# Deeper gather prefetch for the first expert tiles, per-batch top-2 selection, and an earlier second routing group

A Trainium2 kernel in raw Bass, reviewed for correctness before it was run.

## The reference

~~~python
import numpy as np
import jax
import jax.numpy as jnp
def _softmax(x, axis=-1):
    return jax.nn.softmax(x, axis=axis)
def _gelu(x):
    return jax.nn.gelu(x, approximate=True)
def _silu(x):
    return jax.nn.silu(x)
def _sigmoid(x):
    return jax.nn.sigmoid(x)
def _layernorm(x, axis=-1, eps=1e-05):
    m = jnp.mean(x, axis=axis, keepdims=True)
    v = jnp.var(x, axis=axis, keepdims=True)
    return (x - m) / jnp.sqrt(v + eps)
def _scatter_add(tgt, idx, src, axis=0):
    return tgt.at[idx].add(src)
def _segment_sum(src, seg, n):
    return jax.ops.segment_sum(src, seg, n)
kernel_name = 'mk_decoder_preln_d1_seqx_r4_b50ccf'
def setup_inputs(seed: int=0):
    np.random.seed(seed)
    _w = jnp.asarray
    def _rec_inputs():
        import jax
        import jax.numpy as jnp
        _rk = jax.random.key(seed)
        x = 0.0003765 + 1 * jax.random.normal(jax.random.fold_in(_rk, 1), (8, 256, 256), jnp.float32)
        _lenS = 256 - jax.random.randint(jax.random.fold_in(_rk, 7), (8,), 0, max(1, 256 // 4) + 1, jnp.int32)
        _lenS2 = 256 - jax.random.randint(jax.random.fold_in(_rk, 8), (8,), 0, max(1, 256 // 4) + 1, jnp.int32)
        _ctx_1024P = jax.random.normal(jax.random.fold_in(_rk, 11), (8, 16, 256), jnp.float32)
        _ctx_1024c = jax.random.dirichlet(jax.random.fold_in(_rk, 511), 0.3 * jnp.ones((16,), jnp.float32), (8, 256))
        _ctx_1024t = jnp.einsum('bsk,bkd->bsd', _ctx_1024c, _ctx_1024P)
        _ctx_1024t = _ctx_1024t * jax.lax.rsqrt(jnp.mean(jnp.square(_ctx_1024t)) + 1e-12) * 0.953939
        ctx_1024 = -0.000292821 + 1.00034 * (_ctx_1024t + 0.3 * jax.random.normal(jax.random.fold_in(_rk, 611), (8, 256, 256), jnp.float32))
        _validS = jnp.arange(256)[None, :] < _lenS[:, None]
        _validS2 = jnp.arange(256)[None, :] < _lenS2[:, None]
        _causal = jnp.tril(jnp.ones((256, 256), dtype=bool))
        mask_1x1xSxS2_ik0 = jnp.where(jnp.broadcast_to(_validS2[0:1, None, None, :], (1, 1, 256, 256)), 0, 1).astype(jnp.int32)
        return (x, ctx_1024, mask_1x1xSxS2_ik0)
    x, ctx_1024, mask_1x1xSxS2_ik0 = _rec_inputs()
    def _L0_attn_setup():
        import jax, jax.numpy as jnp
        import numpy as np
        B, S, D = (4, 512, 256)
        GAMMA = 1.0
        key = jax.random.key(seed)
        ks = jax.random.split(key, 9)
        scale = 1.0 / np.sqrt(D)
        return {'x': jax.random.normal(ks[0], (B, S, D), dtype=jnp.float32), 'Wq': jax.random.normal(ks[1], (D, D), dtype=jnp.float32) * scale, 'bq': jax.random.normal(ks[2], (D,), dtype=jnp.float32) * 0.01, 'Wk': jax.random.normal(ks[3], (D, D), dtype=jnp.float32) * scale, 'bk': jax.random.normal(ks[4], (D,), dtype=jnp.float32) * 0.01, 'Wv': jax.random.normal(ks[5], (D, D), dtype=jnp.float32) * scale, 'bv': jax.random.normal(ks[6], (D,), dtype=jnp.float32) * 0.01, 'Wo': jax.random.normal(ks[7], (D, D), dtype=jnp.float32) * scale, 'bo': jax.random.normal(ks[8], (D,), dtype=jnp.float32) * 0.01}
    _L0_attn_all = _L0_attn_setup()
    _L0_attn_in = {k: v for k, v in _L0_attn_all.items() if k in ('Wq', 'bq', 'Wk', 'bk', 'Wv', 'bv', 'Wo', 'bo')}
    del _L0_attn_all
    def _L0_xattn_setup():
        import jax, jax.numpy as jnp
        import numpy as np
        HEADS = 16
        key = jax.random.key(seed)
        ks = jax.random.split(key, 8)
        N, S, E = (2, 512, 256)
        scale = 1.0 / np.sqrt(E)
        inp = {'values': jax.random.normal(ks[0], (N, S, E), jnp.float32), 'keys': jax.random.normal(ks[1], (N, S, E), jnp.float32), 'query': jax.random.normal(ks[2], (N, S, E), jnp.float32), 'mask': jnp.tril(jnp.ones((1, 1, S, S), jnp.int32)), 'Wv': jax.random.normal(ks[3], (E, E), jnp.float32) * scale, 'bv': jnp.zeros((E,), jnp.float32), 'Wk': jax.random.normal(ks[4], (E, E), jnp.float32) * scale, 'bk': jnp.zeros((E,), jnp.float32), 'Wq': jax.random.normal(ks[5], (E, E), jnp.float32) * scale, 'bq': jnp.zeros((E,), jnp.float32), 'Wo': jax.random.normal(ks[6], (E, E), jnp.float32) * scale, 'bo': jnp.zeros((E,), jnp.float32)}
        return inp
    _L0_xattn_all = _L0_xattn_setup()
    _L0_xattn_in = {k: v for k, v in _L0_xattn_all.items() if k in ('Wv', 'bv', 'Wk', 'bk', 'Wq', 'bq', 'Wo', 'bo')}
    del _L0_xattn_all
    def _L0_ffn_setup():
        import jax, jax.numpy as jnp
        import numpy as np
        D_MODEL, D_FF, N_EXPERTS, TOP_K = (256, 1024, 8, 2)
        key = jax.random.key(seed)
        k0, k1, k2, k3 = jax.random.split(key, 4)
        x = jax.random.normal(k0, (2, 512, D_MODEL), dtype=jnp.float32)
        Wg = jax.random.normal(k1, (D_MODEL, N_EXPERTS), dtype=jnp.float32) * 0.02
        W1 = jax.random.normal(k2, (N_EXPERTS, D_MODEL, D_FF), dtype=jnp.float32) * 0.02
        b1 = jnp.zeros((N_EXPERTS, D_FF), dtype=jnp.float32)
        W2 = jax.random.normal(k3, (N_EXPERTS, D_FF, D_MODEL), dtype=jnp.float32) * 0.02
        b2 = jnp.zeros((N_EXPERTS, D_MODEL), dtype=jnp.float32)
        return {'x': x, 'Wg': Wg, 'W1': W1, 'b1': b1, 'W2': W2, 'b2': b2}
    _L0_ffn_all = _L0_ffn_setup()
    _L0_ffn_in = {k: v for k, v in _L0_ffn_all.items() if k in ('Wg', 'W1', 'b1', 'W2', 'b2')}
    del _L0_ffn_all
    return {'x': x, 'ctx_1024': ctx_1024, 'mask_1x1xSxS2_ik0': mask_1x1xSxS2_ik0, 'L0_attn_Wq': _L0_attn_in['Wq'], 'L0_attn_bq': _L0_attn_in['bq'], 'L0_attn_Wk': _L0_attn_in['Wk'], 'L0_attn_bk': _L0_attn_in['bk'], 'L0_attn_Wv': _L0_attn_in['Wv'], 'L0_attn_bv': _L0_attn_in['bv'], 'L0_attn_Wo': _L0_attn_in['Wo'], 'L0_attn_bo': _L0_attn_in['bo'], 'L0_xattn_Wv': _L0_xattn_in['Wv'], 'L0_xattn_bv': _L0_xattn_in['bv'], 'L0_xattn_Wk': _L0_xattn_in['Wk'], 'L0_xattn_bk': _L0_xattn_in['bk'], 'L0_xattn_Wq': _L0_xattn_in['Wq'], 'L0_xattn_bq': _L0_xattn_in['bq'], 'L0_xattn_Wo': _L0_xattn_in['Wo'], 'L0_xattn_bo': _L0_xattn_in['bo'], 'L0_ffn_Wg': _L0_ffn_in['Wg'], 'L0_ffn_W1': _L0_ffn_in['W1'], 'L0_ffn_b1': _L0_ffn_in['b1'], 'L0_ffn_W2': _L0_ffn_in['W2'], 'L0_ffn_b2': _L0_ffn_in['b2']}
def reference(x, ctx_1024, mask_1x1xSxS2_ik0, L0_attn_Wq, L0_attn_bq, L0_attn_Wk, L0_attn_bk, L0_attn_Wv, L0_attn_bv, L0_attn_Wo, L0_attn_bo, L0_xattn_Wv, L0_xattn_bv, L0_xattn_Wk, L0_xattn_bk, L0_xattn_Wq, L0_xattn_bq, L0_xattn_Wo, L0_xattn_bo, L0_ffn_Wg, L0_ffn_W1, L0_ffn_b1, L0_ffn_W2, L0_ffn_b2):
    import jax
    import jax.numpy as jnp
    def _L0_attn_ref(x, Wq, bq, Wk, bk, Wv, bv, Wo, bo):
        import jax, jax.numpy as jnp
        import numpy as np
        B, S, D = (4, 512, 256)
        GAMMA = 1.0
        q = x @ Wq + bq
        k = x @ Wk + bk
        v = x @ Wv + bv
        q_sq = jnp.sum(q * q, axis=-1)
        k_sq = jnp.sum(k * k, axis=-1)
        qk = jnp.einsum('bqd,bkd->bqk', q, k)
        dist_sq = q_sq[:, :, None] + k_sq[:, None, :] - 2.0 * qk
        scores = jnp.exp(-GAMMA * dist_sq)
        attn = jax.nn.softmax(scores, axis=-1)
        out = jnp.einsum('bqk,bkd->bqd', attn, v)
        return out @ Wo + bo
    def _L0_xattn_ref(values, keys, query, mask, Wv, bv, Wk, bk, Wq, bq, Wo, bo):
        import jax, jax.numpy as jnp
        import numpy as np
        HEADS = 16
        N, Lq, E = query.shape
        H = HEADS
        D = E // H
        v = (values @ Wv + bv).reshape(N, -1, H, D)
        k = (keys @ Wk + bk).reshape(N, -1, H, D)
        q = (query @ Wq + bq).reshape(N, Lq, H, D)
        energy = jnp.einsum('nqhd,nkhd->nhqk', q, k)
        neg = jnp.finfo(energy.dtype).min
        energy = jnp.where(mask == 0, neg, energy)
        attn = jax.nn.softmax(energy / jnp.sqrt(jnp.asarray(D, energy.dtype)), axis=-1)
        out = jnp.einsum('nhqk,nkhd->nqhd', attn, v).reshape(N, Lq, E)
        return out @ Wo + bo
    def _L0_ffn_ref(x, Wg, W1, b1, W2, b2):
        import jax, jax.numpy as jnp
        import numpy as np
        D_MODEL, D_FF, N_EXPERTS, TOP_K = (256, 1024, 8, 2)
        B = x.shape[:-1]
        xs = x.reshape(-1, x.shape[-1])
        T = xs.shape[0]
        gate_logits = xs @ Wg
        weights, sel = jax.lax.top_k(gate_logits, TOP_K)
        weights = jax.nn.softmax(weights.astype(jnp.float32), axis=1).astype(x.dtype)
        h = jax.nn.relu(jnp.einsum('td,edf->etf', xs, W1) + b1[:, None, :])
        out_e = jnp.einsum('etf,efd->etd', h, W2) + b2[:, None, :]
        tok = jnp.arange(T)
        picked = out_e[sel, tok[:, None]]
        out = jnp.einsum('tk,tkd->td', weights, picked)
        return out.reshape(*B, x.shape[-1])
    x = x + _L0_attn_ref(_layernorm(x, axis=-1), L0_attn_Wq, L0_attn_bq, L0_attn_Wk, L0_attn_bk, L0_attn_Wv, L0_attn_bv, L0_attn_Wo, L0_attn_bo)
    x = x + _L0_xattn_ref(ctx_1024, ctx_1024, _layernorm(x, axis=-1), mask_1x1xSxS2_ik0, L0_xattn_Wv, L0_xattn_bv, L0_xattn_Wk, L0_xattn_bk, L0_xattn_Wq, L0_xattn_bq, L0_xattn_Wo, L0_xattn_bo)
    x = x + _L0_ffn_ref(_layernorm(x, axis=-1), L0_ffn_Wg, L0_ffn_W1, L0_ffn_b1, L0_ffn_W2, L0_ffn_b2)
    return x
_drawn_inputs = setup_inputs
def setup_inputs(seed=0):
    import zlib
    import numpy as np
    out = dict(_drawn_inputs(seed))
    spreads = {'L0_xattn_bv': (0.0, 0.1),
     'L0_xattn_bk': (0.0, 0.8),
     'L0_xattn_bq': (0.0, 0.269),
     'L0_xattn_bo': (0.0, 0.1),
     'L0_ffn_b1': (0.0, 0.293),
     'L0_ffn_b2': (0.0, 0.1)}
    factors = {'L0_attn_bv': 4.309, 'L0_attn_bo': 4.773}
    for name, (base, spread) in spreads.items():
        noise = np.random.default_rng([zlib.crc32(name.encode()), seed]).standard_normal(out[name].shape)
        drawn = base * np.exp(spread * noise) if base else spread * noise
        out[name] = jnp.asarray(drawn.astype(out[name].dtype))
    for name, factor in factors.items():
        out[name] = (out[name] * factor).astype(out[name].dtype)
    return out
~~~

## The kernel before

This version passed the check below.

Parts that the change does not touch are left out, as marked.

~~~python
from contextlib import ExitStack
from functools import partial
import concourse.bass as bass
from concourse import mybir
F32 = mybir.dt.float32
F32R = mybir.dt.float32r
BF16 = mybir.dt.bfloat16
I32 = mybir.dt.int32
U32 = mybir.dt.uint32
ALU = mybir.AluOpType
ACT = mybir.ActivationFunctionType
AX = mybir.AxisListType
P = 128
NB = 8
S = 256
D = 256
KT = D // P
H = 16
HD = D // H
NE = 8
FF = 1024
FT = FF // P
TT = NB * S // P
EPS = 1e-5
MASKED = -(2.0 ** 120)
WEIGHTS = [(m, n) for m in ("attn", "xattn") for n in ("Wq", "Wk", "Wv", "Wo")]
SPLIT_WEIGHTS = [w for w in WEIGHTS if w not in (("attn", "Wv"), ("attn", "Wo"))]
MOE_LAG = 4
PLACE = KT * FF + FT * D
CHUNK = 2
CHUNKS = NB * S // P // CHUNK
EARLY = 1
QROWS = 2 * 3 * HD
VCOLS = D + 2
MAX_TILES = (2 * NB * S + NE * (P - 1)) // P
TA = 10
FIRST = -((NE * (P - 1) - 2 * TA * P) // P)
LAST = MAX_TILES + 1 - FIRST
PARTS = (slice(0, TA), slice(TA, TT))
LOCAL = (TA, TT)
COLS = tuple(NE * n for n in LOCAL)
UNROLLED = 18
# ... lines 43 to 52 left out
LAST_BATCH = Step((NB - 1) // 2, (NB - 1) % 2)
def pipeline(eng, count, lag, body, first):
    for n in range(first):
        body(Step(n // 2, n % 2))
# ... lines 57 to 60 left out
    for n in range(first + 2 * pairs, count + lag):
        body(Step(n // 2, n % 2))
def wait_count(eng, sem, count, apart):
    if apart is not None and not isinstance(count, int):
        register, passed = apart
# ... lines 66 to 69 left out
class Event:
    def __init__(self, sem, per=1, unit=1):
        self.sem, self.per, self.unit = sem, per, unit
    def at(self, inst):
        inst.then_inc(self.sem, self.unit)
    def wait(self, eng, step, k=None, apart=None):
        if isinstance(step.v, int) and step.v < 0:
            return
        n = self.per if k is None else k + 1
        wait_count(eng, self.sem, step.j * (2 * self.per * self.unit) + (step.u * self.per + n) * self.unit, apart)
class ParityDma:
    def __init__(self, sems, per=1):
        self.sems, self.per = sems, per
    def at(self, inst, step):
        inst.then_inc(self.sems[step.p], 16)
    def wait(self, eng, step, apart=None):
        if isinstance(step.v, int) and step.v < 0:
            return
        wait_count(eng, self.sems[step.p], step.j * (16 * self.per) + 16 * self.per, apart)
def build(nc, inputs, out):
    with ExitStack() as ctx:
        run(Core(nc, inputs, out, ctx))
class Core:
    def __init__(self, nc, t, out, ctx):
# ... lines 94 to 96 left out
        self.xn_dram = nc.dram_tensor("xn_rows", (NB * S, D), F32).ap()
        self.choice_dram = nc.dram_tensor("choice_rows_dram", (2 * NB * S, D), F32).ap()
def sem(core, name):
    return core.ctx.enter_context(core.nc.semaphore(name))
# ... lines 101 to 104 left out
def run(core):
    nc, t = core.nc, core.t
    core.psum = [core.ctx.enter_context(nc.psum_tensor(f"bank{i}", [P, 512], F32)) for i in range(8)]
# ... lines 108 to 228 left out
        core.hi[n], core.lo[n] = sb(n + "_hi", [KT, S], F32R), sb(n + "_lo", [KT, S], F32R)
    core.ctx_in = sb("ctx_in", [KT, D])
    core.xn = sb("xn", [KT, D])
    core.xn_cross = sb("xn_cross", [KT, D])
    core.x1 = sb("x1", [KT, D])
    core.full = sb("full", [KT, S])
    core.mask_int = core.full[:, :, :].bitcast(I32)
    core.q_sq, core.k_sq = sb("q_sq", [KT, S]), sb("k_sq", [KT, S])
    core.prob = sb("prob", [KT, S])
def plan_late_experts(core, late_end):
    sb = partial(buffer, core)
    core.hid_t = [sb(f"hid_t{i}", [FT, P]) for i in range(2)]
    core.y = [sb(f"y{i}", [D]) for i in range(2)]
    start = core.cursor
    row_hot, tile_vals = sb("row_hot", [count(1), P], F32R), sb("tile_vals", [count(1), 3, *col_shape(1)], F32R)
    end, core.cursor = core.cursor, start + KT * S * 4
    assert core.cursor == late_end
    core.b1_rows = sb("b1_rows", [P])
    core.cursor = end
    core.b1_cols = sb("b1_cols", [NE * FT])
    core.b2_row = sb("b2_row", [NE * D])
    core.slots_in = [sb(f"slots_in{i}", [D]) for i in range(2)]
    core.slots_t = [sb(f"slots_t{i}", [KT, P]) for i in range(2)]
    core.b1_tile = [sb(f"b1_tile{i}", [FT]) for i in range(2)]
    core.gather_now = [sb(f"gather_now{i}", [1], U32) for i in range(2)]
    core.scatter_now = [sb(f"scatter_now{i}", [1], U32) for i in range(2)]
    core.iota_f = sb("iota_f", [P])
    core.iota_p = sb("iota_p", [TT], I32)
    core.token_f = sb("token_f", [2, TT])
    core.strict = sb("strict", [P])
    core.choice = sb("choice", [TT, 2])
    core.onehot = sb("onehot", [2, TT, NE])
    core.both = sb("both", [TT, NE])
    start = core.cursor
    core.totals = sb("totals", [TT, NE])
    core.within = sb("within", [TT, NE])
    core.running = [sb(f"running{i}", [TT, NE]) for i in range(2)]
    end, core.cursor = core.cursor, start
    core.cmp_tiles = sb("cmp_tiles", [LAST, NE - 1])
    core.jumps = sb("jumps", [LAST, NE - 1])
    assert core.cursor <= end
    core.cursor = start
    core.tmp = sb("tmp", [3, COLS[1] + 1])
    assert core.cursor <= end
    core.cursor = start
    core.iota_i = sb("iota_i", [P], I32)
    core.cursor = end
# ... lines 276 to 313 left out
def make_events(core):
    ev = partial(event, core)
    dma = partial(dma_event, core)
    E = core.E = {}
    for n in "x_first0 x_first1 x_rest consts_in weights weights_value weights_rest mask_in experts_in experts_b".split():
        E[n] = sem(core, n)
    for n in ("const_pool const_vec weights_split masks_ready neg_mask prior_pool stacks_zero "
              "value_ones value_bias value_t value_t_copied value_product value_hi value_lo output_bias").split():
        E[n] = sem(core, n)
    core.ctx_loaded = dma("ctx_loaded")
    core.q_stacked, core.k_stacked = dma("q_stacked", 6), dma("k_stacked", 6)
    core.m["stacked"] = dma("m_stacked", 2)
    core.xn_stored = dma("xn_stored")
    per = dict(
        ln0_stats=4, ln0_eps=1, ln0_rstd=1, ln0=2, ln1_stats=4, ln1_eps=1, ln1_rstd=1, ln1=2,
        ln2_stats=4, ln2_eps=1, ln2_rstd=1, ln2=2,
        xb=1, resid1=1,
        p_xnT=1, p_q=1, p_k=1, p_v=1, p_ksq=1, p_s1=1, p_o=2, p_xcT=1, p_cq=1,
        p_ctxT=1, p_ck=1, p_cv=1, p_max=1, p_headsT=2, p_hT=1, p_y2=1, p_xfT=1, p_gate=1,
        s_tile=16, t_tile=16, av=4,
        xnT_hi=1, xnT_lo=1, q_hi=2, k_hi=2, q_square=2, q_norm=1, k_square=2,
        q_split=2, k_split=2, v_hi=1, v_split=1, ksq=1, e1=2, e2=1, p_hi=1, p_split=1, den=2, x1=2,
        xcT_hi=1, xcT_lo=1, cq_hi=2, cq_split=2, ctxT_hi=1, ctxT_lo=1, ck_hi=2, ck_split=2,
        cv=2, maxed=16, m_hi=1, m_lo=1, exp=16, av_out=2, r_heads=2, headsN=2, hT_hi=1, hT_lo=1,
        x2=1, xfT=1, gate=1,
    )
    for n, k in per.items():
        core.e[n] = ev("e_" + n, k)
    core.r = {n: sem(core, "r_" + n) for n in
              "best vec pool both prefix counted delta ex slots table tabled idx b1_in b1_t".split()}
    core.rows_in, core.rows_out = dma_event(core, "rows_in"), dma_event(core, "rows_out")
    per = dict(gnow=1, snow=1, xT=1, slots_t=1, w1=1, hid=2, act_a=4, act_v=4, b1t=1,
               out=1, y=2)
    for n, k in per.items():
        core.m[n] = ev("m_" + n, k)
    core.sums, core.stored = sem(core, "sums"), sem(core, "stored")
    core.choice_in = [sem(core, f"choice_in{c}") for c in range(CHUNKS)]
def loads(core, eng, dst, src, sem):
    eng.dma_start(dst, src).then_inc(sem, 16)
def x2_of(core, b):
    return core.x2[:, bass.ds(b.v * KT, KT), :]
def setup_sync(core, e):
    t, E = core.t, core.E
    x_rows = t["x"].rearrange("b (t p) d -> p (b t) d", p=P)
    for b in range(2):
        loads(core, e, core.x2[:, b * KT:(b + 1) * KT, :], x_rows[:, b * KT:(b + 1) * KT, :], E[f"x_first{b}"])
    for i, (m, n) in enumerate(WEIGHTS):
        loads(core, e, raw_weight(core, i), t[f"L0_{m}_{n}"].rearrange("(k p) n -> p k n", p=P),
                   E["weights" if i < 2 else "weights_value" if i < 4 else "weights_rest"])
def raw_weight(core, i):
    return core.exp_ring[:, i, :, :]
# ... lines 365 to 393 left out
def setup_gpsimd(core, e):
    E, pool = core.E, core.E["const_pool"]
    e.memset(core.ident[:, :], 0.0).then_inc(pool, 1)
    e.wait_ge(pool, 1)
    e.affine_select(out=core.ident[:, :], in_=core.ident[:, :], compare_op=ALU.not_equal, fill=1.0,
                    base=0, pattern=[[-1, P]], channel_multiplier=1).then_inc(pool, 1)
    e.memset(core.ones[:, :], 1.0).then_inc(pool, 1)
    e.memset(core.neg_half[:, :], -0.5).then_inc(pool, 1)
    e.memset(core.minus_half[:, :], -0.5).then_inc(pool, 1)
    e.wait_ge(pool, 2)
    e.tensor_copy(core.ident_bf[:, :], core.ident[:, :]).then_inc(pool, 1)
    for i in range(2):
        e.memset(core.v_aug[i][:, :, :, :], 0.0).then_inc(pool, 1)
    e.wait_ge(pool, 8)
    for i in range(2):
        e.memset(core.v_aug[i][:, :, :, HD:HD + 1], 1.0).then_inc(pool, 1)
    for part, value in ((core.hi["v"], 1.0), (core.lo["v"], 0.0)):
        e.memset(part[:, :, D:].bitcast(F32), value).then_inc(E["value_ones"], 1)
    e.wait_ge(pool, 3)
    e.tensor_copy(core.one_rows[:, :], core.ones[0:1, 0:1].to_broadcast([1, S])).then_inc(pool, 1)
    e.wait_ge(pool, 11)
    for p in range(2):
        for r in range(2):
# ... lines 417 to 422 left out
def setup_vector(core, e):
    E = core.E
# ... lines 425 to 427 left out
def setup_tensor(core, e):
    E = core.E
# ... lines 430 to 435 left out
    mm.then_inc(E["neg_mask"], 1)
def split_weights(core, name, e, first, count, loads_sem, loads_count):
    E, pieces = core.E, weight_pieces(core)
    if name == "scalar":
# ... lines 440 to 453 left out
def combine_values(core, name, e):
    E = core.E
# ... lines 456 to 481 left out
    elif name == "vector":
        e.wait_ge(E["consts_in"], 16 * 14)
        for m in range(KT):
            e.tensor_scalar(core.value_bias[:, m, :], core.ones[:, :], core.bias_col["attn", "bv"][:, m:m + 1],
                            None, ALU.mult).then_inc(E["value_bias"], 1)
        e.wait_ge(E["value_hi"], 1)
        e.tensor_tensor(lo[:, :, :], core.psum[3][:, :], hi[:, :, :].bitcast(F32), ALU.subtract)\
# ... lines 489 to 491 left out
def attention(core, name, eng, it):
    def at(lag, fn, *args):
        b = it.back(lag)
        if b.inside(NB):
            fn(core, name, eng, b, it, *args)
    def scores(lag, *tiles):
        for n in tiles:
            at(lag, st_scores, n)
    def exps(lag, *tiles):
        for n in tiles:
            at(lag, st_exps, n)
# ... lines 503 to 524 left out
    scores(1, 3)
    at(3, st_output)
    exps(2, 0, 1)
    at(0, st_rbf_split)
    if it.v == 0:
        split_weights(core, name, eng, 2, len(weight_pieces(core)) - 2, "weights_rest", 16 * 4)
    at(3, st_moments, 2)
    if choosing and name == "gpsimd":
        routing_gpsimd(core, eng)
    if choosing and name == "vector":
        memory_over(core, eng)
        routing_choice(core, eng, 0)
    if placing and name == "vector":
        routing_table(core, eng, 0, 1)
    at(0, st_transpose, "ctxT")
    exps(2, 2, 3, 4)
    at(0, st_rbf_out)
    exps(2, 5, 6)
    if placing and name == "tensor":
        table_product(core, eng, 0, 0)
    at(2, st_weighted, 0)
    exps(2, 7)
    at(0, st_moments, 1)
    exps(2, 8, 9)
    at(0, st_normalise, 1)
    exps(2, 10)
    if choosing and name == "tensor":
        prefix_product(core, eng, 0)
    if placing and name == "tensor":
        table_product(core, eng, 0, 1)
    if it.v == 0 and name == "tensor":
        eng.wait_ge(core.E["const_vec"], len(weight_pieces(core)))
    at(0, st_project, "ck")
    exps(2, 11)
    at(0, st_transpose, "xcT")
    at(2, st_weighted, 1)
    exps(2, 12)
    if placing and name == "tensor":
        table_product(core, eng, 0, 2)
    at(-1, st_normalise, 0)
    exps(2, 13, 14, 15)
    at(3, st_normalise, 2)
    if choosing and name == "scalar":
        routing_exp(core, eng, 0)
    if choosing and name == "vector":
        routing_counts(core, eng, 0)
        first_tiles(core, eng)
    if placing and name == "tensor":
# ... lines 573 to 585 left out
        split_weights(core, name, eng, 0, 2, "weights", 16 * 2)
    at(-1, st_project, "k")
    scores(1, 10, 11)
    at(-1, st_project, "q")
    if it.v == -1:
        combine_values(core, name, eng)
    at(-1, st_value)
    at(-1, st_key_norms)
    at(2, st_weighted, 3)
    scores(1, 12, 13)
    at(3, st_router_transpose)
    at(2, st_heads_transposed)
    scores(1, 14, 15)
    at(3, st_router)
    at(0, st_cross_value)
    at(1, st_maxima)
    at(2, st_transpose, "hT")
    scores(0, 0, 1, 2)
    if choosing and name == "vector":
        routing_slots(core, eng, 0)
        routing_table(core, eng, 0, 0)
def bank_free(eng, b, *readers):
    for event, back, k in readers:
        if b.back(back).inside(NB):
            event.wait(eng, b.back(back), k)
            return
def st_moments(core, name, eng, b, it, n):
    stats, eps_done, rstd_done, done = (core.e[f"ln{n}{x}"] for x in ("_stats", "_eps", "_rstd", ""))
    if name == "vector":
        src = core.x1[:, :, :] if n == 1 else x2_of(core, b)
        if n == 0:
            if isinstance(b.v, int) and b.v < 2:
                eng.wait_ge(core.E[f"x_first{b.v}"], 16)
            else:
                eng.wait_ge(core.E["x_rest"], 16)
        elif n == 1:
            core.e["x1"].wait(eng, b, apart=core.apart)
        else:
            core.e["x2"].wait(eng, b, apart=core.apart)
        for t in range(KT):
            stats.at(eng.bn_stats(core.stats[:, n, t, :], src[:, t, :]))
        for t in range(KT):
            stats.wait(eng, b, t, apart=core.apart)
            stats.at(eng.bn_aggr(core.moments[:, n, t, :], core.stats[:, n, t, :]))
    elif name == "gpsimd":
        stats.wait(eng, b, apart=core.apart)
        eps_done.at(eng.tensor_scalar(core.rstd[:, n, :], core.moments[:, n, :, 1], EPS, None, ALU.add))
        eps_done.wait(eng, b)
        rstd_done.at(eng.tensor_tensor(core.rstd[:, n, :], core.rstd[:, n, :], core.minus_half[:, :], ALU.pow))
def st_normalise(core, name, eng, b, it, n):
# ... lines 636 to 656 left out
    elif name == "sync" and n == 0:
        core.e["p_ctxT"].wait(eng, b.back(1), apart=core.apart)
        rows = core.t["ctx_1024"].rearrange("b (t p) d -> b p t d", p=P)
        core.ctx_loaded.at(eng.dma_start(core.ctx_in[:, :, :], rows[b.v]), b)
    elif name == "sync" and n == 2:
        store_normalised(core, eng, b)
def store_normalised(core, eng, b):
    core.e["ln2"].wait(eng, b, apart=core.apart)
    rows = core.xn_dram.rearrange("(b t p) d -> b p t d", p=P, t=KT)
    core.xn_stored.at(eng.dma_start(rows[b.v], core.xn_ffn[:, :, :]), b)
# ... lines 667 to 722 left out
def st_project(core, name, eng, b, it, which):
# ... lines 724 to 779 left out
    elif name == "sync" and which in ("ck", "cq"):
        split.wait(eng, b, apart=core.apart)
        core.e["t_tile"].wait(eng, b.back(2), apart=core.apart)
        if which == "cq" and isinstance(b.v, int) and b.v < 2:
            eng.wait_ge(core.E["stacks_zero"], b.v + 1)
# ... lines 785 to 862 left out
def st_rbf_out(core, name, eng, b, it):
# ... lines 864 to 886 left out
    elif name == "gpsimd":
        core.e["x1"].wait(eng, b, apart=core.apart)
        bias = core.bias_row["xattn", "bo"][:, :].rearrange("p (o n) -> p o n", o=1).to_broadcast([P, KT, D])
        core.e["resid1"].at(eng.tensor_tensor(x2_of(core, b), core.x1[:, :, :], bias, ALU.add))
# ... lines 891 to 1012 left out
def st_heads_transposed(core, name, eng, b, it):
    for qt in range(KT):
        ps = core.psum[qt]
        if name == "tensor":
            if qt == 0:
                bank_free(eng, b, (core.e["q_split"], -3, 1), (core.e["ck_split"], -2, 1), (core.e["m_lo"], 0, 0))
                if b.v == NB - 2:
                    eng.wait_ge(core.r["counted"], 1)
                elif b.v == NB - 1:
                    eng.wait_ge(core.r["tabled"], 1)
            else:
                bank_free(eng, b, (core.e["ksq"], -3, 0), (core.e["cq_split"], -2, 1), (core.e["x2"], 1, 0))
# ... lines 1025 to 1071 left out
def st_router(core, name, eng, b, it):
    ps = core.psum[2]
    if name == "tensor":
        core.e["xfT"].wait(eng, b)
        for t in range(KT):
            for c in range(KT):
# ... lines 1078 to 1084 left out
def memory_over(core, eng):
    core.e["p_cv"].wait(eng, LAST_BATCH)
    core.e["cv"].wait(eng, LAST_BATCH)
    core.e["resid1"].wait(eng, LAST_BATCH)
def experts_sync(core, e):
    t, r = core.t, core.r
    core.e["av"].wait(e, LAST_BATCH.back(1), 3)
    load_expert(core, e, EARLY, core.E["experts_in"])
    memory_over(core, e)
    for x in range(NE):
        rows = t["L0_ffn_b1"][NE - 1 - x].rearrange("(f p) -> f p", p=P)
        e.dma_start(core.b1_rows[x * FT:(x + 1) * FT, :], rows).then_inc(r["b1_in"], 16)
    for x in range(NE):
        row = t["L0_ffn_b2"][NE - 1 - x:NE - x, :]
        loads(core, e, core.b2_row[:, x * D:(x + 1) * D], row.partition_broadcast(P), core.E["experts_b"])
def experts_rest_sync(core, e):
    for x in range(EARLY + 1, NE):
        if x == EARLY + 2:
            core.e["p_hT"].wait(e, LAST_BATCH)
        load_expert(core, e, x, core.E["experts_in"])
def load_expert(core, eng, x, sem):
# ... lines 1106 to 1112 left out
def routing_gpsimd(core, e):
    pool = core.r["pool"]
    memory_over(core, e)
    e.iota(core.iota_i[:, :], pattern=[[1, P]], base=0, channel_multiplier=0).then_inc(pool, 1)
    e.wait_ge(pool, 1)
    e.tensor_copy(core.iota_f[:, :], core.iota_i[:, :]).then_inc(pool, 1)
    e.affine_select(out=core.strict[:, :], in_=core.ones[:, :], compare_op=ALU.is_gt, fill=0.0, base=0,
                    pattern=[[1, P]], channel_multiplier=-1).then_inc(pool, 1)
    e.iota(core.iota_p[:, :], pattern=[[P, TT]], base=1, channel_multiplier=1).then_inc(pool, 1)
    e.wait_ge(pool, 4)
    e.tensor_copy(core.token_f[:, 0, :], core.iota_p[:, :]).then_inc(pool, 1)
    e.wait_ge(pool, 5)
    e.tensor_scalar(core.token_f[:, 1, :], core.token_f[:, 0, :], float(NB * S), None, ALU.add).then_inc(pool, 1)
    e.memset(core.table[1][:, :, :], 0.0).then_inc(pool, 1)
def routing_exp(core, e, g):
    part = PARTS[g]
    e.wait_ge(core.r["delta"], g + 1)
    e.activation(core.ex[:, part], core.delta[:, part], ACT.Exp).then_inc(core.r["ex"], 1)
def prefix_banks(core, g):
    ps = core.psum[(0, 7)[g]]
    n = (PARTS[g].stop - PARTS[g].start) * NE
    return ps[:, 0:n], ps[:, 2 * P:2 * P + n]
def prefix_product(core, e, g):
    r = core.r
    within, totals = prefix_banks(core, g)
    e.wait_ge(r["pool"], 3)
    e.wait_ge(r["both"], g + 1)
    flat = core.both[:, PARTS[g], :].rearrange("p t e -> p (t e)")
    e.matmul(within, core.strict[:, :], flat, start=True, stop=True)
    e.matmul(totals, core.ones[:, :], flat, start=True, stop=True).then_inc(r["prefix"], 1)
def table_product(core, e, g, c):
    r, buf = core.r, c % 2 if g == 0 else 0
    if g == 1 and c == 0:
        e.wait_ge(r["counted"], 2)
    e.wait_ge(r["slots"], 4 * g + c + 1)
    for tt in range(count(g)):
        mm = e.matmul(core.psum[(0, 7)[g]][:, 0:3 * COLS[g]], core.row_hot[g][buf][:, tt, :],
                      core.tile_vals[g][buf][:, tt, :, :, :].rearrange("p a e t -> p (a e t)"),
                      start=c == 0 and tt == 0, stop=c == 3 and tt == count(g) - 1)
    mm.then_inc(r["table"], 1)
def b1_transpose(core, e):
    r, n = core.r, NE * FT
    e.wait_ge(r["b1_in"], 16 * NE)
    e.transpose(core.psum[0][:, 2 * P:2 * P + n], core.b1_rows[0:n, :], core.ident[0:n, 0:n]).then_inc(r["b1_t"], 1)
def link(core, inst):
    inst.then_inc(core.r["vec"], 1)
    core.linked += 1
def settle(core, e):
    e.wait_ge(core.r["vec"], core.linked)
def bc(ap, shape, dim):
    return ap.unsqueeze(dim).to_broadcast(shape)
def best_experts(core, e, g):
    best, first, last = core.r["best"], PARTS[g].start, PARTS[g].stop
    for tt in range(first, last):
        e.max(core.top8[:, tt, :], core.logits[:, tt, :]).then_inc(best, 1)
    for tt in range(first, last):
        e.wait_ge(best, first + tt + 1)
        e.max_index(core.idx8[:, tt, :], core.top8[:, tt, :], core.logits[:, tt, :]).then_inc(best, 1)
    e.wait_ge(best, 2 * last)
def routing_choice(core, e, g):
    r, part = core.r, PARTS[g]
    n = part.stop - part.start
    core.e["gate"].wait(e, Step(*divmod(part.stop // KT - 1, 2)))
    best_experts(core, e, g)
    e.tensor_tensor(core.delta[:, part], core.top8[:, part, 1], core.top8[:, part, 0], ALU.subtract)\
        .then_inc(r["delta"], 1)
    link(core, e.tensor_copy(core.choice[:, part, :], core.idx8[:, part, 0:2]))
    settle(core, e)
    if g == 0:
        e.wait_ge(r["pool"], 2)
    for j in range(2):
        link(core, e.tensor_tensor(core.onehot[:, j, part, :], bc(core.iota_f[:, 0:NE], [P, n, NE], 1),
                                   bc(core.choice[:, part, j], [P, n, NE], 2), ALU.is_equal))
    settle(core, e)
    e.tensor_tensor(core.both[:, part, :], core.onehot[:, 0, part, :], core.onehot[:, 1, part, :], ALU.add)\
        .then_inc(r["both"], 1)
def running_sum(core, e, buffers, n):
    src, dst = buffers
    shift = 1
    while shift < n:
        link(core, e.tensor_copy(dst[:, 0:shift], src[:, 0:shift]))
        link(core, e.tensor_tensor(dst[:, shift:n], src[:, shift:n], src[:, 0:n - shift], ALU.add))
# ... lines 1195 to 1197 left out
    return src
def routing_counts(core, e, g):
    r, part = core.r, PARTS[g]
    n = part.stop - part.start
    within, totals = (ap.rearrange("p (t e) -> p t e", e=NE) for ap in prefix_banks(core, g))
    e.wait_ge(r["prefix"], g + 1)
    link(core, e.tensor_copy(core.totals[:, 0:n, :], totals))
    link(core, e.tensor_copy(core.running[0][:, 0:n, :], totals))
    e.tensor_copy(core.within[:, 0:n, :], within).then_inc(r["counted"], 1)
    settle(core, e)
    e.wait_ge(r["counted"], g + 1)
    if g == 1:
        link(core, e.tensor_tensor(core.running[0][:, 0, :], core.totals[:, 0, :], core.first_count[:, :], ALU.add))
# ... lines 1211 to 1224 left out
def first_tiles(core, e):
# ... lines 1226 to 1236 left out
    tile_tables(core, e, 0, FIRST)
def last_tiles(core, e):
    link(core, e.tensor_tensor(core.tiles_of[0][:, :], core.own_tiles[:, :], core.taken[:, :], ALU.subtract))
    link(core, e.tensor_tensor(core.jump[:, 0:NE - 1], core.taken[:, 1:], core.own_tiles[:, 0:NE - 1], ALU.subtract))
# ... lines 1241 to 1249 left out
def tile_numbers(core, e, ends, n):
# ... lines 1251 to 1259 left out
    settle(core, e)
def tile_tables(core, e, first, n):
    link(core, e.tensor_scalar(core.loads_f[:, 0:n], core.expert_f[:, 0:n], float(NE - EARLY), -32.0,
                               ALU.min, ALU.mult))
# ... lines 1264 to 1269 left out
def routing_slots(core, e, g):
    r, part = core.r, PARTS[g]
    n = part.stop - part.start
    e.wait_ge(r["ex"], g + 1)
    link(core, e.tensor_scalar(core.one_plus[:, part], core.ex[:, part], 1.0, None, ALU.add))
    for j in range(2):
# ... lines 1276 to 1294 left out
    if g == 0:
        e.wait_ge(r["pool"], 7)
def routing_table(core, e, g, c):
    r, j, n, width = core.r, c // 2, count(g), LOCAL[g]
    first = PARTS[g].start + c % 2 * n
# ... lines 1300 to 1302 left out
    if c >= 1:
        e.wait_ge(r["slots"], 4 * g + c)
    if c >= 2 and g == 0:
        e.wait_ge(r["table"], c - 1)
    if c >= 1 and g == 1:
        e.wait_ge(r["table"], 4 + c)
    link(core, e.tensor_tensor(hot[:, :, :], bc(core.iota_f[:, 0:width], [P, n, width], 1),
                               bc(core.slot_tile[:, j, tiles], [P, n, width], 2), ALU.is_equal))
# ... lines 1311 to 1317 left out
    for a in range(3):
        last = e.tensor_tensor(tile_vals[:, :, a, :, :], bc(core.onehot[:, j, tiles, :], [P, n, NE, width], 3),
                               bc(vals[:, a, :, :], [P, n, NE, width], 2), ALU.mult)
    last.then_inc(r["slots"], 1)
def routing_index(core, e, g):
    r, n = core.r, COLS[g] + g
    ids, tmp = core.table[g][:, 0, 0:n], core.tmp
    e.wait_ge(r["table"], 4 * (g + 1))
    if g == 0:
        e.wait_ge(r["b1_t"], 1)
    ps = core.psum[(0, 7)[g]][:, 0:3 * COLS[g]].rearrange("p (a c) -> p a c", a=3)
    link(core, e.tensor_copy(core.table[g][:, :, 0:COLS[g]], ps))
    if g == 0:
        link(core, e.tensor_copy(core.b1_cols[:, :], core.psum[0][:, 2 * P:2 * P + NE * FT]))
        settle(core, e)
        e.tensor_tensor(core.slot_weight[g][:, :], core.table[g][:, 1, :], core.table[g][:, 2, :], ALU.add)\
            .then_inc(r["tabled"], 1)
    else:
        settle(core, e)
# ... lines 1337 to 1349 left out
                                      op0=ALU.add, op1=ALU.add))
    settle(core, e)
    e.tensor_copy(core.jump[:, :], core.taken[:, :]).then_inc(r["idx"], 1)
def experts(core, name, eng, it):
    n = it.v if isinstance(it.v, int) else None
    def at(lag, fn):
        b = it.back(lag)
        if b.inside(MAX_TILES):
            fn(core, name, eng, b)
    if name == "gpsimd":
        if n == 0:
            eng.wait_ge(core.r["idx"], 1)
            for b in (3, 4):
                core.xn_stored.wait(eng, Step(b // 2, b % 2))
        if n == FIRST:
            eng.wait_ge(core.r["idx"], 2)
            for b in (6, 7):
                core.xn_stored.wait(eng, Step(b // 2, b % 2))
        at(0, ex_gather)
        if n == 1:
            st_moments(core, name, eng, LAST_BATCH, it, 2)
        at(4, ex_scatter)
    elif name == "tensor":
        if n == 1:
            st_output(core, name, eng, LAST_BATCH, it)
        at(1, ex_rows_t)
        at(2, ex_hidden)
        if n == 2:
            st_router_transpose(core, name, eng, LAST_BATCH, it)
        if n == 5:
            prefix_product(core, eng, 1)
        if n in (9, 10, 11, 12):
            table_product(core, eng, 1, n - 9)
        at(3, ex_out)
        if n == 3:
            st_router(core, name, eng, LAST_BATCH, it)
    elif name == "scalar":
        at(1, ex_rows_t)
        at(2, ex_hidden)
        if n == 2:
            store_normalised(core, eng, LAST_BATCH)
            st_router_transpose(core, name, eng, LAST_BATCH, it)
        if n == 5:
            routing_exp(core, eng, 1)
    elif name == "vector":
        if n != 2:
            at(1, ex_weights)
        if n == 1:
            st_output(core, name, eng, LAST_BATCH, it)
            st_moments(core, name, eng, LAST_BATCH, it, 2)
            ex_weights(core, name, eng, Step(0, 1))
            st_normalise(core, name, eng, LAST_BATCH, it, 2)
        at(2, ex_hidden)
        if n == 12:
            routing_index(core, eng, 1)
        at(3, ex_out)
        if n == 3:
            st_router(core, name, eng, LAST_BATCH, it)
            routing_choice(core, eng, 1)
        elif n == 5:
            routing_counts(core, eng, 1)
        elif n == 6:
            last_tiles(core, eng)
        elif n == 7:
            routing_slots(core, eng, 1)
        elif n in (8, 9, 10, 11):
            routing_table(core, eng, 1, n - 8)
def expert_of(core, eng, b):
    return eng.value_load(core.tile_expert[0:1, bass.ds(b.v, 1)], min_val=0, max_val=NE - 1)
def column_of(core, eng, b):
    g = 0 if isinstance(b.v, int) and b.v < FIRST else 1
    return g, eng.value_load(core.tile_col[0:1, bass.ds(b.v, 1)], min_val=0, max_val=COLS[g] + g - 1)
def ex_gather(core, name, eng, b):
    core.rows_in.wait(eng, b.back(2), apart=core.apart)
    g, col = column_of(core, eng, b)
    core.m["gnow"].at(eng.tensor_copy(core.gather_now[b.p][:, :], core.gather_idx[g][:, bass.ds(col, 1)]))
    core.m["gnow"].wait(eng, b, apart=core.apart)
    core.m["xT"].wait(eng, b.back(2), apart=core.apart)
    core.rows_in.at(eng.indirect_dma_start(
        core.slots_in[b.p][:, :], None, core.xn_dram[0:PARTS[g].stop * P, :],
        bass.IndirectOffsetOnAxis(ap=core.gather_now[b.p][:, :], axis=0)), b)
def ex_scatter(core, name, eng, b):
    core.rows_out.wait(eng, b.back(2), apart=core.apart)
    g, col = column_of(core, eng, b)
    core.m["snow"].at(eng.tensor_copy(core.scatter_now[b.p][:, :], core.scatter_idx[g][:, bass.ds(col, 1)]))
    core.m["snow"].wait(eng, b, apart=core.apart)
    core.m["y"].wait(eng, b, apart=core.apart)
    core.rows_out.at(eng.indirect_dma_start(
        core.choice_dram, bass.IndirectOffsetOnAxis(ap=core.scatter_now[b.p][:, :], axis=0),
        core.y[b.p][:, :], None, bounds_check=2 * NB * S - 1, oob_is_err=False), b)
def ex_rows_t(core, name, eng, b):
    ps = core.psum[0]
    if name == "tensor":
        core.rows_in.wait(eng, b)
        core.m["slots_t"].wait(eng, b.back(1))
        for c in range(KT):
            mm = eng.transpose(ps[:, c * P:(c + 1) * P], core.slots_in[b.p][:, c * P:(c + 1) * P],
                               core.ident[:, :])
        core.m["xT"].at(mm)
    elif name == "scalar":
        core.m["xT"].wait(eng, b)
        core.m["hid"].wait(eng, b.back(2))
        core.m["slots_t"].at(eng.activation(core.slots_t[b.p][:, :, :], ps[:, 0:KT * P], ACT.Copy))
def ex_weights(core, name, eng, b):
    if name == "vector":
        x = expert_of(core, eng, b)
        loads_due = eng.value_load(core.tile_loads[0:1, bass.ds(b.v, 1)], min_val=32 * EARLY, max_val=32 * NE)
        eng.wait_ge(core.E["experts_in"], loads_due)
        core.m["hid"].wait(eng, b.back(2))
        core.m["w1"].at(eng.tensor_copy(core.w1_now[b.p][:, :], core.experts_w[:, bass.ds(x * PLACE, KT * FF)]))
def ex_hidden(core, name, eng, b):
    half_tiles = FT // 2
    banks = [core.psum[3 + 2 * b.p + half] for half in range(2)]
    if name == "tensor":
        core.m["w1"].wait(eng, b)
        core.m["slots_t"].wait(eng, b)
# ... lines 1466 to 1491 left out
def ex_out(core, name, eng, b):
    ps = core.psum[1 + b.p]
    if name == "tensor":
# ... lines 1495 to 1498 left out
        if isinstance(b.v, int) and b.v == 1:
            core.e["gate"].wait(eng, LAST_BATCH)
        for f in range(FT):
            mm = eng.matmul(ps[:, 0:D], core.hid_t[b.p][:, f, :],
# ... lines 1503 to 1505 left out
    elif name == "vector":
# ... lines 1507 to 1509 left out
        if isinstance(b.v, int) and b.v == 0:
            eng.wait_ge(core.E["experts_b"], 16 * NE)
            core.xn_stored.wait(eng, LAST_BATCH)
        g, col = column_of(core, eng, b)
        core.m["y"].at(eng.tensor_tensor(core.y[b.p][:, :], ps[:, 0:D], core.b2_row[:, bass.ds(x * D, D)], ALU.add))
# ... lines 1515 to 1523 left out
def finish_sync(core, e):
    for i in (MAX_TILES - 2, MAX_TILES - 1):
        core.rows_out.wait(e, Step(i // 2, i % 2))
    core.m["out"].wait(e, Step((MAX_TILES - 1) // 2, (MAX_TILES - 1) % 2))
    rows = core.choice_dram.rearrange("(j t p) d -> p j t d", j=2, p=P)
    out = core.out.rearrange("b (t p) d -> p (b t) d", p=P)
    for c in range(CHUNKS):
        tiles = slice(c * CHUNK, (c + 1) * CHUNK)
        for j in range(2):
            e.dma_start(core.choice_rows[c][:, j, :, :], rows[:, j, tiles, :]).then_inc(core.choice_in[c], 16)
    for c in range(CHUNKS):
        tiles = slice(c * CHUNK, (c + 1) * CHUNK)
        e.wait_ge(core.sums, 2 * (c + 1))
        e.dma_start(out[:, tiles, :], core.x2[:, tiles, :]).then_inc(core.stored, 16)
    e.wait_ge(core.stored, 16 * CHUNKS)
def finish_vector(core, e):
    for c in range(CHUNKS):
        rows = core.x2[:, c * CHUNK:(c + 1) * CHUNK, :]
        for j in range(2):
            if j == 0:
                e.wait_ge(core.choice_in[c], 32)
            else:
                e.wait_ge(core.sums, 2 * c + 1)
            e.tensor_tensor(rows, rows, core.choice_rows[c][:, j, :, :], ALU.add).then_inc(core.sums, 1)
INPUTS = ["x", "ctx_1024", "mask_1x1xSxS2_ik0"] + [
    f"L0_{m}_{n}" for m in ("attn", "xattn") for n in ("Wq", "bq", "Wk", "bk", "Wv", "bv", "Wo", "bo")] + [
    f"L0_ffn_{n}" for n in ("Wg", "W1", "b1", "W2", "b2")]
def kernel(**inputs):
# ... lines 1552 to 1556 left out
    handles = {n: nc.dram_tensor(n, a.shape, mybir.dt.from_np(a.dtype), kind="ExternalInput").ap()
               for n, a in arrays.items()}
    out = nc.dram_tensor("out", (NB, S, D), F32, kind="ExternalOutput").ap()
# ... lines 1560 to 1563 left out
~~~

## The change

The change shortens the hand-over from attention to the expert tiles. Four row gathers are issued at expert step 0 instead of one per step. Tiles 2 and 3 get their own row and index buffers, overlaid on the second group's table scratch, which is idle until later.
The max/max_index work moves out of `routing_choice` into a per-batch stage `st_best`, so the routing step finds its top experts ready. The first group's prefix product moves earlier in its iteration, and the second group's routing steps between `routing_choice` and `routing_index` each start one expert step sooner.

~~~diff
--- before.py
+++ after.py
@@ -243,15 +243,18 @@
     row_hot, tile_vals = sb("row_hot", [count(1), P], F32R), sb("tile_vals", [count(1), 3, *col_shape(1)], F32R)
     end, core.cursor = core.cursor, start + KT * S * 4
     assert core.cursor == late_end
     core.b1_rows = sb("b1_rows", [P])
+    more = [sb(f"slots_in{i}", [D]) for i in range(2, 4)]
+    more_now = [sb(f"gather_now{i}", [1], U32) for i in range(2, 4)]
+    assert core.cursor <= end
     core.cursor = end
     core.b1_cols = sb("b1_cols", [NE * FT])
     core.b2_row = sb("b2_row", [NE * D])
-    core.slots_in = [sb(f"slots_in{i}", [D]) for i in range(2)]
+    core.slots_in = [sb(f"slots_in{i}", [D]) for i in range(2)] + more
     core.slots_t = [sb(f"slots_t{i}", [KT, P]) for i in range(2)]
     core.b1_tile = [sb(f"b1_tile{i}", [FT]) for i in range(2)]
-    core.gather_now = [sb(f"gather_now{i}", [1], U32) for i in range(2)]
+    core.gather_now = [sb(f"gather_now{i}", [1], U32) for i in range(2)] + more_now
     core.scatter_now = [sb(f"scatter_now{i}", [1], U32) for i in range(2)]
     core.iota_f = sb("iota_f", [P])
     core.iota_p = sb("iota_p", [TT], I32)
     core.token_f = sb("token_f", [2, TT])
@@ -334,14 +337,14 @@
         xnT_hi=1, xnT_lo=1, q_hi=2, k_hi=2, q_square=2, q_norm=1, k_square=2,
         q_split=2, k_split=2, v_hi=1, v_split=1, ksq=1, e1=2, e2=1, p_hi=1, p_split=1, den=2, x1=2,
         xcT_hi=1, xcT_lo=1, cq_hi=2, cq_split=2, ctxT_hi=1, ctxT_lo=1, ck_hi=2, ck_split=2,
         cv=2, maxed=16, m_hi=1, m_lo=1, exp=16, av_out=2, r_heads=2, headsN=2, hT_hi=1, hT_lo=1,
-        x2=1, xfT=1, gate=1,
+        x2=1, xfT=1, gate=1, best=4,
     )
     for n, k in per.items():
         core.e[n] = ev("e_" + n, k)
     core.r = {n: sem(core, "r_" + n) for n in
-              "best vec pool both prefix counted delta ex slots table tabled idx b1_in b1_t".split()}
+              "vec pool both prefix counted delta ex slots table tabled idx b1_in b1_t".split()}
     core.rows_in, core.rows_out = dma_event(core, "rows_in"), dma_event(core, "rows_out")
     per = dict(gnow=1, snow=1, xT=1, slots_t=1, w1=1, hid=2, act_a=4, act_v=4, b1t=1,
                out=1, y=2)
     for n, k in per.items():
@@ -539,18 +542,18 @@
     at(0, st_transpose, "ctxT")
     exps(2, 2, 3, 4)
     at(0, st_rbf_out)
     exps(2, 5, 6)
+    if choosing and name == "tensor":
+        prefix_product(core, eng, 0)
     if placing and name == "tensor":
         table_product(core, eng, 0, 0)
     at(2, st_weighted, 0)
     exps(2, 7)
     at(0, st_moments, 1)
     exps(2, 8, 9)
     at(0, st_normalise, 1)
     exps(2, 10)
-    if choosing and name == "tensor":
-        prefix_product(core, eng, 0)
     if placing and name == "tensor":
         table_product(core, eng, 0, 1)
     if it.v == 0 and name == "tensor":
         eng.wait_ge(core.E["const_vec"], len(weight_pieces(core)))
@@ -600,8 +603,9 @@
     at(0, st_cross_value)
     at(1, st_maxima)
     at(2, st_transpose, "hT")
     scores(0, 0, 1, 2)
+    at(3, st_best)
     if choosing and name == "vector":
         routing_slots(core, eng, 0)
         routing_table(core, eng, 0, 0)
 def bank_free(eng, b, *readers):
@@ -1160,21 +1164,21 @@
 def settle(core, e):
     e.wait_ge(core.r["vec"], core.linked)
 def bc(ap, shape, dim):
     return ap.unsqueeze(dim).to_broadcast(shape)
-def best_experts(core, e, g):
-    best, first, last = core.r["best"], PARTS[g].start, PARTS[g].stop
-    for tt in range(first, last):
-        e.max(core.top8[:, tt, :], core.logits[:, tt, :]).then_inc(best, 1)
-    for tt in range(first, last):
-        e.wait_ge(best, first + tt + 1)
-        e.max_index(core.idx8[:, tt, :], core.top8[:, tt, :], core.logits[:, tt, :]).then_inc(best, 1)
-    e.wait_ge(best, 2 * last)
+def st_best(core, name, eng, b, it):
+    if name == "vector":
+        best, tiles = core.e["best"], range(b.v * KT, (b.v + 1) * KT)
+        core.e["gate"].wait(eng, b)
+        for tt in tiles:
+            best.at(eng.max(core.top8[:, tt, :], core.logits[:, tt, :]))
+        for t, tt in enumerate(tiles):
+            best.wait(eng, b, t)
+            best.at(eng.max_index(core.idx8[:, tt, :], core.top8[:, tt, :], core.logits[:, tt, :]))
 def routing_choice(core, e, g):
     r, part = core.r, PARTS[g]
     n = part.stop - part.start
-    core.e["gate"].wait(e, Step(*divmod(part.stop // KT - 1, 2)))
-    best_experts(core, e, g)
+    core.e["best"].wait(e, Step(*divmod(part.stop // KT - 1, 2)))
     e.tensor_tensor(core.delta[:, part], core.top8[:, part, 1], core.top8[:, part, 0], ALU.subtract)\
         .then_inc(r["delta"], 1)
     link(core, e.tensor_copy(core.choice[:, part, :], core.idx8[:, part, 0:2]))
     settle(core, e)
@@ -1364,9 +1368,15 @@
         if n == FIRST:
             eng.wait_ge(core.r["idx"], 2)
             for b in (6, 7):
                 core.xn_stored.wait(eng, Step(b // 2, b % 2))
-        at(0, ex_gather)
+        if n == 0:
+            for b in range(4):
+                ex_gather(core, name, eng, Step(b // 2, b % 2))
+        elif n in (2, 3):
+            at(-2, ex_gather)
+        elif n is None or n >= 6:
+            at(0, ex_gather)
         if n == 1:
             st_moments(core, name, eng, LAST_BATCH, it, 2)
         at(4, ex_scatter)
     elif name == "tensor":
@@ -1375,22 +1385,22 @@
         at(1, ex_rows_t)
         at(2, ex_hidden)
         if n == 2:
             st_router_transpose(core, name, eng, LAST_BATCH, it)
-        if n == 5:
+        if n == 4:
             prefix_product(core, eng, 1)
-        if n in (9, 10, 11, 12):
-            table_product(core, eng, 1, n - 9)
         at(3, ex_out)
+        if n in (8, 9, 10, 11):
+            table_product(core, eng, 1, n - 8)
         if n == 3:
             st_router(core, name, eng, LAST_BATCH, it)
     elif name == "scalar":
         at(1, ex_rows_t)
         at(2, ex_hidden)
         if n == 2:
             store_normalised(core, eng, LAST_BATCH)
             st_router_transpose(core, name, eng, LAST_BATCH, it)
-        if n == 5:
+        if n == 4:
             routing_exp(core, eng, 1)
     elif name == "vector":
         if n != 2:
             at(1, ex_weights)
@@ -1404,31 +1414,37 @@
             routing_index(core, eng, 1)
         at(3, ex_out)
         if n == 3:
             st_router(core, name, eng, LAST_BATCH, it)
+            st_best(core, name, eng, LAST_BATCH, it)
             routing_choice(core, eng, 1)
+        elif n == 4:
+            routing_counts(core, eng, 1)
         elif n == 5:
-            routing_counts(core, eng, 1)
+            last_tiles(core, eng)
         elif n == 6:
-            last_tiles(core, eng)
-        elif n == 7:
             routing_slots(core, eng, 1)
-        elif n in (8, 9, 10, 11):
-            routing_table(core, eng, 1, n - 8)
+        elif n in (7, 8, 9, 10):
+            routing_table(core, eng, 1, n - 7)
 def expert_of(core, eng, b):
     return eng.value_load(core.tile_expert[0:1, bass.ds(b.v, 1)], min_val=0, max_val=NE - 1)
 def column_of(core, eng, b):
     g = 0 if isinstance(b.v, int) and b.v < FIRST else 1
     return g, eng.value_load(core.tile_col[0:1, bass.ds(b.v, 1)], min_val=0, max_val=COLS[g] + g - 1)
+def gather_buffers(core, b):
+    n = b.v if isinstance(b.v, int) and 2 <= b.v < 4 else b.p
+    return core.slots_in[n], core.gather_now[n]
 def ex_gather(core, name, eng, b):
-    core.rows_in.wait(eng, b.back(2), apart=core.apart)
+    rows, now = gather_buffers(core, b)
+    before = b.back(4 if isinstance(b.v, int) and b.v < 6 else 2)
+    core.rows_in.wait(eng, before, apart=core.apart)
     g, col = column_of(core, eng, b)
-    core.m["gnow"].at(eng.tensor_copy(core.gather_now[b.p][:, :], core.gather_idx[g][:, bass.ds(col, 1)]))
+    core.m["gnow"].at(eng.tensor_copy(now[:, :], core.gather_idx[g][:, bass.ds(col, 1)]))
     core.m["gnow"].wait(eng, b, apart=core.apart)
-    core.m["xT"].wait(eng, b.back(2), apart=core.apart)
+    core.m["xT"].wait(eng, before, apart=core.apart)
     core.rows_in.at(eng.indirect_dma_start(
-        core.slots_in[b.p][:, :], None, core.xn_dram[0:PARTS[g].stop * P, :],
-        bass.IndirectOffsetOnAxis(ap=core.gather_now[b.p][:, :], axis=0)), b)
+        rows[:, :], None, core.xn_dram[0:PARTS[g].stop * P, :],
+        bass.IndirectOffsetOnAxis(ap=now[:, :], axis=0)), b)
 def ex_scatter(core, name, eng, b):
     core.rows_out.wait(eng, b.back(2), apart=core.apart)
     g, col = column_of(core, eng, b)
     core.m["snow"].at(eng.tensor_copy(core.scatter_now[b.p][:, :], core.scatter_idx[g][:, bass.ds(col, 1)]))
@@ -1442,9 +1458,9 @@
     if name == "tensor":
         core.rows_in.wait(eng, b)
         core.m["slots_t"].wait(eng, b.back(1))
         for c in range(KT):
-            mm = eng.transpose(ps[:, c * P:(c + 1) * P], core.slots_in[b.p][:, c * P:(c + 1) * P],
+            mm = eng.transpose(ps[:, c * P:(c + 1) * P], gather_buffers(core, b)[0][:, c * P:(c + 1) * P],
                                core.ident[:, :])
         core.m["xT"].at(mm)
     elif name == "scalar":
         core.m["xT"].wait(eng, b)
~~~

## The check

The check is the build for the chip, then a run in the instruction-level simulator with its race detector on. The run must end, and the outputs must be finite and agree with the reference within bounds. The ways it can end:

A. it passes
B. a data race: two accesses to the same memory (SBUF, PSUM or DRAM) that nothing orders, a PSUM bank conflict among them
C. a semaphore race: a wait that different increments can meet, or an increment or clear that is not ordered with a wait and can change what the wait sees
D. deadlock or hang: instructions wait on each other for ever, whether the build finds the cycle, the simulator stops, or the run times out
E. NaN or inf turns up in an output or on the way
F. wrong values: finite, but they differ from the reference by more than the check allows
G. a read of memory that was never written or still holds another tile's data, or an access out of bounds
H. the build refuses the kernel: no space, an operand or instruction that the hardware rules do not allow, or a check of the builder such as low-precision accumulation
I. the chip stops the program with an error

## The review, before the run

**Gather semaphores (least trust).** `rows_in` is a `ParityDma`: one semaphore per parity, and tile v is waited for at `step.j * 16 + 16`.
- Before the change, `core.rows_in.wait(eng, b.back(2), ...)` stood ahead of each gather. Each parity semaphore therefore had at most one DMA outstanding.
- Now `before = b.back(4 if ... b.v < 6 else 2)`. For tiles 0 to 3 that step is negative, and `wait` returns at once.
- At n == 0 the gpsimd engine issues gathers 0, 1, 2 and 3. Its only waits in between are on `gnow`, which orders the index copies and not the DMAs.
- Tiles 0 and 2 thus both add 16 to `sems[0]` while in flight. Tiles 1 and 3 do the same on `sems[1]`.
- In `ex_rows_t` the tensor engine waits for tile 0 with `sems[0] >= 16`. Tile 2's increment, or a mixture of both, can meet that wait while `slots_in[0]` is still being filled.
- Tile 4's gather has the same defect. Its wait on tile 0 is again `>= 16`, so tile 2 may still be in flight when tile 4 adds a third increment. The wait for tile 2 at 32 is then ambiguous too.

The Trainium skill's DMA page says that DMAs through one engine or queue do not complete in order. It asks for one semaphore per in-flight slot. Being on the same gpsimd queue is therefore no defence. The buffers went from two to four and the semaphores stayed at two.

Elsewhere in the kernel, `x_first0`, `x_first1` and `x_rest` are separate, and `choice_in` has one semaphore per chunk.

**New buffers' space.** `row_hot` takes 1536 bytes and `tile_vals` 4608, so the overlay is 6144 bytes. `b1_rows` starts at 2048 and takes 512. The two row buffers end at 4608, and the two index words follow. The `assert core.cursor <= end` holds.

**Overlay reuse.** Vector first writes `tile_vals` of group 1 at n == 7. By then `ex_weights` for tile 6 has waited for `hid` of tile 4. The tensor engine issues that after the transposes of tiles 2 and 3. Safe.

**Overlay's earlier owner.** The gathers follow `routing_gpsimd`, which begins with `memory_over`. Safe as far as the shown layout goes.

**Buffer selection.** Tiles 4 and 5 reuse buffers 0 and 1 and wait for `xT` of tiles 0 and 1. Tile 6 waits for tile 4. Reader and writer both use `gather_buffers`. Each tile is gathered once: 0–3 at n=0, 4 and 5 at n=2 and 3, then n from 6. Register steps fall back to parity and `back(2)`.

**`best` counts.** There are four increments per batch. Group 0 waits at `Step(2, 0)`, which is 20. Group 1 waits at `Step(3, 1)`, which is 32. Both match. `max_index` for t waits for t+1. Safe.

**`st_best` placement.** It writes `top8` and `idx8` before `memory_over`, whereas they used to be written after it. Their allocation is not shown, so an overlay with attention buffers would be a data race. `range(b.v * KT, ...)` also needs an integer batch. The unguarded `b.v == NB - 2` and the use of specific iterations suggest that attention is unrolled.

**Earlier prefix of group 0.** Bank 0's previous user is `st_maxima`. The exps already issued depend on its stacked result. `table_product(core, eng, 0, 0)` uses the same position one iteration later. `st_heads_transposed` still waits for `counted`. Safe.

**Group 1 shift.** Tensor's prefix at n=4 needs `both` from vector n=3, which needs only tensor n=3. `table_product` at n=8 needs `slots` from vector n=7. Vector's `routing_table` at n=8 needs that product, which tensor issues without waiting for vector's later work. `routing_index` at n=12 finds `table` at 8. No cycle.

**Numerics.** The arithmetic is unchanged.

A 11%, B 9%, C 70%, D 1%, E 1%, F 3%, G 1%, H 3%, I 1%.

Forecast: C.

## The result

The version failed with a semaphore race.

~~~text
SemaphoreRace: PE (I-5558) waits for semaphore $223 rows_in0 >= 16, which can be met by Pool (I-706) (incremented it to 16) and also by Pool (I-742) (incremented it to 32): on hardware the wait may pass after either.
~~~

## The repair

A later version passed the same check. Against the failing version:

~~~diff
--- before.py
+++ after.py
@@ -80,18 +80,30 @@
 class ParityDma:
     def __init__(self, sems, per=1):
         self.sems, self.per = sems, per
     def at(self, inst, step):
         inst.then_inc(self.sems[step.p], 16)
     def wait(self, eng, step, apart=None):
         if isinstance(step.v, int) and step.v < 0:
             return
         wait_count(eng, self.sems[step.p], step.j * (16 * self.per) + 16 * self.per, apart)
+class RowsIn:
+    def __init__(self, sems):
+        self.sems = sems
+    def at(self, inst, step):
+        early = isinstance(step.v, int) and 2 <= step.v < 4
+        inst.then_inc(self.sems[step.v if early else step.p], 16)
+    def wait(self, eng, step, apart=None):
+        if isinstance(step.v, int) and step.v < 4:
+            if step.v >= 0:
+                eng.wait_ge(self.sems[step.v], 16)
+            return
+        wait_count(eng, self.sems[step.p], step.j * 16, apart)
 def build(nc, inputs, out):
     with ExitStack() as ctx:
         run(Core(nc, inputs, out, ctx))
 class Core:
     def __init__(self, nc, t, out, ctx):
         self.nc, self.t, self.out, self.ctx = nc, t, out, ctx
         self.e, self.m, self.hi, self.lo = {}, {}, {}, {}
         self.linked = 0
         self.xn_dram = nc.dram_tensor("xn_rows", (NB * S, D), F32).ap()
@@ -338,19 +350,20 @@
         q_split=2, k_split=2, v_hi=1, v_split=1, ksq=1, e1=2, e2=1, p_hi=1, p_split=1, den=2, x1=2,
         xcT_hi=1, xcT_lo=1, cq_hi=2, cq_split=2, ctxT_hi=1, ctxT_lo=1, ck_hi=2, ck_split=2,
         cv=2, maxed=16, m_hi=1, m_lo=1, exp=16, av_out=2, r_heads=2, headsN=2, hT_hi=1, hT_lo=1,
         x2=1, xfT=1, gate=1, best=4,
     )
     for n, k in per.items():
         core.e[n] = ev("e_" + n, k)
     core.r = {n: sem(core, "r_" + n) for n in
               "vec pool both prefix counted delta ex slots table tabled idx b1_in b1_t".split()}
-    core.rows_in, core.rows_out = dma_event(core, "rows_in"), dma_event(core, "rows_out")
+    core.rows_in = RowsIn([sem(core, f"rows_in{i}") for i in range(4)])
+    core.rows_out = dma_event(core, "rows_out")
     per = dict(gnow=1, snow=1, xT=1, slots_t=1, w1=1, hid=2, act_a=4, act_v=4, b1t=1,
                out=1, y=2)
     for n, k in per.items():
         core.m[n] = ev("m_" + n, k)
     core.sums, core.stored = sem(core, "sums"), sem(core, "stored")
     core.choice_in = [sem(core, f"choice_in{c}") for c in range(CHUNKS)]
 def loads(core, eng, dst, src, sem):
     eng.dma_start(dst, src).then_inc(sem, 16)
 def x2_of(core, b):
~~~

## Which parts matter

Each of these was run through the same check:

- only the part of the repair at lines 89 to 89 (from `def build(nc, inputs, out):`) of the failing version: failed with a semaphore race, as before

## Why

The fault is a mismatch between the gather buffers, which went from two to four, and the gather semaphores, which stayed at two. `core.rows_in` was still a `ParityDma`. Its `at` does `inst.then_inc(self.sems[step.p], 16)`, so tiles 0 and 2 share one semaphore and tiles 1 and 3 share the other.

Before the change, `core.rows_in.wait(eng, b.back(2), apart=core.apart)` stood ahead of each gather. Tile 2's gather could not start until tile 0's had completed. A parity semaphore then had at most one DMA outstanding, and a count of 16 on the even one could only mean tile 0.

The change replaced the step of that wait with `before = b.back(4 if isinstance(b.v, int) and b.v < 6 else 2)`. For tiles 0 to 3 this names tiles -4 to -1, and both `ParityDma.wait` and `Event.wait` return at once for a negative step. At n == 0 gpsimd runs `for b in range(4): ex_gather(...)`. The only semaphore that paces those four gathers is `gnow`, which orders the index copies and says nothing about the DMAs.

The message follows. In `ex_rows_t` the tensor engine does `core.rows_in.wait(eng, b)`. For tile 0, `step.j` is 0, so the wait is `rows_in0 >= 16`. It is the only tile with that threshold on that semaphore in this wait, so the PE waiter is tile 0's. The first two increments on the even semaphore are tile 0's gather, to 16, and tile 2's, to 32. These fit Pool I-706 and I-742. Both may be in flight, so either can satisfy the wait.

By the same arithmetic, tile 1's wait on the odd semaphore is open to tile 3. Pool's wait before gather 4 is open to tile 2. PE's wait for tile 2 at 32 is open to gather 4. The run reports only the first, so these are counted from the code.

The repair has two working pieces.
- `core.rows_in = RowsIn([sem(core, f"rows_in{i}") for i in range(4)])` gives four semaphores.
- `RowsIn` sends tiles 2 and 3 to their own semaphores and has tiles 0 to 3 each wait for 16 on their own.

Later tiles return to the parity semaphores. Since tile 2 no longer counts there, the threshold, with `per` at 1, drops from `step.j * 16 + 16` to `step.j * 16`. Tile 4 has j = 2 and is the second increment on its semaphore, the one next after tile 0's, so it waits for 32. Tile 6 waits for 48.

With the waits on `before` kept, each semaphore again has at most one gather in flight. Gather 4 waits for tile 0 and gather 6 waits for tile 4. This cures the race: the prefetch depth stays the same and each count has one meaning.

The `rows_out` line only preserves the old `dma_event` after the pair was split. The run with the class alone failed as before, because nothing constructs `RowsIn` there. The assignment line without the class was not run.

Nothing outside `rows_in` was altered. The overlaid buffers, `st_best`, the moved prefix product and the shifted routing steps all stand in the passing version. The evidence does not settle whether the failing version would have given wrong values in the simulator, since the race was reported first.

## On a chip

Yes, it can do harm on a chip: the Trainium skill's DMA page reports that two in-flight DMAs sharing a semaphore let a wait pass early on trn2, with freshly landed partitions still read stale. Here, by the code, the tensor engine could transpose `slots_in[0]` before tile 0's rows had all landed, and the tile would compute on old bytes. No chip run of this kernel is shown.

## The review in hindsight

The review was right in letter and place. The deciding step was to evaluate `before` for the first four tiles, see that the step is negative and that `wait` returns at once, and then write down which semaphore each gather increments: "Tiles 0 and 2 thus both add 16 to `sems[0]` while in flight." It then matched this against tile 0's wait, `sems[0] >= 16`, which is the wait the tool named.

It also ruled out the tempting defence that all four gathers leave from the same gpsimd queue. The rule it used, one semaphore per in-flight slot, is the one the repair applies.

Its clearances of the overlay, the `best` counts and the group 1 shift are consistent with the later version passing with all of those unchanged. One doubt it left open, whether `top8` and `idx8` overlay attention buffers now that `st_best` writes them earlier, did not turn into a race: the passing version writes them at the same place.

## What to carry to other kernels

When a change deepens a prefetch, count the completion semaphores as well as the buffers. A DMA that is waited for by itself needs a semaphore on which no other DMA in flight together with it counts, because order of issue on one queue does not order completion. DMAs waited for together, by their full total, may share one, as the two loads on each `choice_in` do.
For every wait distance that grows, put the first few trips into the wait and see which ones return at once. Those of them that did wait at the old distance, here tiles 2 and 3, lose the ordering that it gave.
When some transfers move to semaphores of their own, recount the thresholds of those that stay, as the repair does by going from `step.j * 16 + 16` to `step.j * 16`.
